# A change to a kernel

A Trainium2 kernel in raw Bass. Each change is traced through the code before it is run; then its result is given, and at the end why.

## The inputs

From the reference program:

~~~python
kernel_name = 'mk_xattn_ffn_d2_seqx_r4_407cd9'
~~~

The reference program's inputs, by name, type and shape:

~~~text
x: float32 [2, 1024, 256]
ctx_1024: float32 [2, 77, 256]
L0_xattn_w_q: float32 [256, 256]
L0_xattn_w_kv: float32 [256, 32]
L0_xattn_w_concat: float32 [256, 256]
L0_ffn_router_w: float32 [8, 256]
L0_ffn_gate_w: float32 [8, 1024, 256]
L0_ffn_up_w: float32 [8, 1024, 256]
L0_ffn_down_w: float32 [8, 256, 1024]
L1_xattn_Wq: float32 [256, 256]
L1_xattn_bq: float32 [256]
L1_xattn_Wk: float32 [256, 256]
L1_xattn_bk: float32 [256]
L1_xattn_Wv: float32 [256, 256]
L1_xattn_bv: float32 [256]
L1_ffn_gate_w: float32 [8, 256]
L1_ffn_w1: float32 [8, 256, 256]
L1_ffn_w2: float32 [8, 256, 256]
L1_ffn_w3: float32 [8, 256, 256]
L1_ffn_w1s: float32 [1, 256, 256]
L1_ffn_w2s: float32 [1, 256, 256]
L1_ffn_w3s: float32 [1, 256, 256]
~~~

## The kernel

This version passes the check below. Parts that the changes do not touch are left out, as marked.

~~~python
import numpy as np
import concourse.bass as bass
from concourse import mybir
from contextlib import ExitStack
P = 128
D = 256
KC = D // P
BATCH, SEQ, NKEY = 2, 1024, 77
NT = BATCH * SEQ // P
GT = 4
NG = NT // GT
GW = GT * P
HEADS, DH = 16, 16
HG = 3
HU = 6
UK = HU * DH
UM = UK + HU
UW = HU * NKEY
KD = 72
NW = -(-UW // P)
NU = NG * HG
HEADS_OF = [min(HU, HEADS - HU * (u % HG)) for u in range(NU)]
BLOCKS_OF = [-(-h * NKEY // P) for h in HEADS_OF]
FIRST = [sum(BLOCKS_OF[:u]) for u in range(NU + 1)]
# ... lines 25 to 28 left out
POOLED = (2, 5, 6, 7)
KP = NKEY + 1
E = 8
# ... lines 32 to 34 left out
ROWS = NT * P
# ... lines 36 to 56 left out
        self.sem, self.base, self.n, self.start = sem, 0, 0, 0
# ... lines 58 to 64 left out
        self.per, self.base, self.n = per, (i - first) * per + self.start, 0
    def leave(self, trips):
        assert self.n == self.per, (self.n, self.per)
        self.base, self.n = self.start + trips * self.per, 0
def build_program(nc, A):
# ... lines 70 to 73 left out
    with ctx:
        sem = lambda name: ctx.enter_context(nc.semaphore(name))
# ... lines 76 to 80 left out
        def sb(name, shape, dt=f32, stack=ctx):
            return stack.enter_context(nc.sbuf_tensor(name, shape, dt))
# ... lines 83 to 96 left out
        ones = sb("ones", [P, P])
# ... lines 98 to 102 left out
        rowm = sb("rowm", [P, NW, HU])
        ctxT = sb("ctxT", [P, KC, BATCH * NKEY])
        wkv = sb("wkv", [P, KC, 2 * DH])
        rw = sb("rw", [P, 2, KC, E])
        rwp = sb("rwp", [P, 2, KC, P // GT])
# ... lines 108 to 115 left out
        x_all = sb("x_all", [P, NT, D])
# ... lines 117 to 125 left out
            d = {k: sb(f"{k}_{n}", shape) for k, shape in (("st", [P, GT, 6]), ("mv", [P, GT, 2]), ("rs", [P, 2, GT]))}
            d.update(x=x, t_hi=t_hi, t_lo=t_lo)
            d.update({k: sem(f"n{n}_{k}") for k in ("var", "rstd", "xn", "mm", "hi", "lo")})
# ... lines 129 to 133 left out
        na = norm_set("a", x_a, sb("t_hi_a", [P, KC, GW], f32r), sb("t_lo_a", [P, KC, GW], f32r))
# ... lines 135 to 178 left out
        w1qT, w1k, w1v, wraw = (xnb[:, GT + KC * k:GT + KC * (k + 1), :] for k in range(4))
        wq_hi, wq_lo = sb("wq_hi", [P, KC, D], f32r, a0), sb("wq_lo", [P, KC, D], f32r, a0)
# ... lines 181 to 183 left out
        q_hi, q_lo = sb("q_hi", [UM, 2 * HG, GW], f32r, a0), sb("q_lo", [UM, 2 * HG, GW], f32r, a0)
# ... lines 185 to 192 left out
        k_hi, k_lo = sb("k_hi", [UM, BATCH, UW], f32r, a0), sb("k_lo", [UM, BATCH, UW], f32r, a0)
# ... lines 194 to 197 left out
        ctx_rep = sb("ctx_rep", [P, KC, BATCH, UW], f32, early)
        wk_rep = sb("wk_rep", [P, KC, UK], f32, early)
        kraw = sb("kraw", [UK, BATCH, UW], f32, early)
# ... lines 201 to 233 left out
        def shared_part(h, g):
            at = slice(0, 2) if g == NG - 1 else slice(2, 4)
            return h[:, at, :, :].rearrange("p q j n -> p q (j n)")
        sgs, hfs = (wr[:, b, :].rearrange("p (c n) -> p c n", c=KC) for b in (4, 5))
        once = [na["x"][:, :, :]] + [b[:, :, :, :].rearrange("p a b n -> p (a b) n") for b in (ye, xr)]
# ... lines 239 to 243 left out
            return ((6, 7), (2, 5))[g][h]
        def landed_late(g, c):
            if g < 2:
# ... lines 247 to 253 stand in the diff
            "wk_ok", "ctx_ok", "kv_mm", "kv_raw", "kv_hi", "kv_lo"))
        ws0_hi, ws0_lo = sem("ws0_hi"), sem("ws0_lo")
        kvg_mm, kp_sb, vg_hi, c0_ok = (sem(n) for n in (
            "kvg_mm", "kp_sb", "vg_hi", "c0_ok"))
        q_mm, q_hs, q_ls, mx_mm, mx_ok, mt_mm, mt_ok, s_mm, p_ex, p_ls, pv_mm = (sem(n) for n in (
            "q_mm", "q_hs", "q_ls", "mx_mm", "mx_ok", "mt_mm", "mt_ok", "s_mm", "p_ex", "p_ls", "pv_mm"))
        dn_ok, dt_mm, rc_ok, wd_ok, bc_mm, rb_ok, a_ok, a_hs, a_ls = (sem(n) for n in ("dn_ok", "dt_mm", "rc_ok", "wd_ok", "bc_mm", "rb_ok", "a_ok", "a_hs", "a_ls"))
        cc_mm, x1_ok, xn_st, ht_mm = (sem(n) for n in ("cc_mm", "x1_ok", "xn_st", "ht_mm"))
        lg_mm, lg_ok = sem("lg_mm"), sem("lg_ok")
        rw_mm, rw_ok, nm0_ok, raw_mm, t32_ok = sem("rw_mm"), sem("rw_ok"), sem("nm0_ok"), sem("raw_mm"), sem("t32_ok")
        r0 = {k: sem(f"r_{k}") for k in ("sub", "exp", "msk", "mm", "hot", "inv", "eid", "tab", "top")}
        r1 = dict(r0)
        FIRST_ROUTE = dict(sub=2, exp=4, msk=2, mm=1, hot=3, inv=1, eid=1, tab=2, top=0)
        def at(r, k):
            return FIRST_ROUTE[k] if r is r1 else 0
        ws_ok, ws_mm, mw_ok = sem("ws_ok"), sem("ws_mm"), sem("mw_ok")
        lt_mm, lt_cp, st_mm, x2d_ok = sem("lt_mm"), sem("lt_cp"), sem("st_mm"), sem("x2d_ok")
        yl_in, x5_ok = [sem(f"yl_in{b}") for b in range(NG)], sem("x5_ok")
        l_max, l_exp, p1_mm, p1_ok, o1_mm, x3_ok, t1_ok, x3n_ok = (sem(n) for n in (
            "l_max", "l_exp", "p1_mm", "p1_ok", "o1_mm", "x3_ok", "t1_ok", "x3n_ok"))
        sgu_mm, ss_ok, shf_ok, sh_hi, sh_lo, sd_mm, so_ok, so_st = (sem(n) for n in (
            "sgu_mm", "ss_ok", "shf_ok", "sh_hi", "sh_lo", "sd_mm", "so_ok", "so_st"))
        def ffn_sems(n):
            d = {k: sem(f"f{n}_{k}") for k in ("w_hi", "w_lo", "xt_mm", "xt_hi", "xt_lo", "gu_mm",
                                               "silu", "h_mul", "h_hi", "h_lo", "d_mm", "y_ok")}
            if n == 0:
                d.update({k: [sem(f"f{n}_{k}{p}") for p in range(2)] for k in ("x_in", "y_st")})
            return d
        f0, f1 = ffn_sems(0), ffn_sems(1)
        x1_in, y1_st = [sem(f"x1_in{k}") for k in range(XRING)], [sem(f"y1_st{k}") for k in range(RING)]
        w_in = [sem(f"w_in_{b}") for b in range(NB0)]
        xs_ok = sem("xs_ok")
        wd_hi, wd_lo = sem("wd_hi"), sem("wd_lo")
        nm_ok, wq_ok = sem("nm_ok"), sem("wq_ok")
        passed = sem("passed")
        block = ctx.enter_context(nc.Block())
        def mm(out, w, x, start, stop):
            return nc.tensor.matmul(out, w, x, start=start, stop=stop, skip_group_check=True)
# ... lines 292 to 327 left out
            return g // (NG // BATCH) if isinstance(g, int) else BATCH - 1
        def b_tile(a, n=E):
# ... lines 330 to 337 stand in the diff
                turns += [("t", HG * g + 2)]
                turns += [("m", GT * (HG * g + 2) + j + 1) for j in range(2)]
            if on:
                turns += [("x", KC * (g + 1) + c + 1) for c in range(KC)]
            if more:
                turns += [("m", GT * (HG * g + 2) + j + 1) for j in range(2, GT)]
            if g == NG:
                turns += [("y", KC * (g - 2) + 1), ("d", HG * g), ("y", KC * (g - 2) + 2)]
# ... lines 346 to 359 left out
            if on:
                turns += [("q", KC * (g + 1) + 2), ("t", HG * g + 4)]
                turns += [("m", GT * (HG * g + 4) + j + 1) for j in range(2)]
            if 1 <= g <= NG:
                turns += [("c", 2 * g - 1)]
            if on:
                turns += [("m", GT * (HG * g + 4) + j + 1) for j in range(2, GT)]
            if 1 <= g <= NG:
                turns += [("c", 2 * g)]
# ... lines 369 to 377 stand in the diff
        turns_w = [(0, b) for b in range(NB0)]
        for t in range(T0):
# ... lines 380 to 399 left out
        def alone(engine):
            engine.sem_inc(passed, 1)
# ... lines 402 to 412 stand in the diff
            sp.dma_start(wraw2[:, :, :], A["wc"]).then_inc(wc_in, 16)
            sp.dma_start(rw[:, :, :, :], A["rw"]).then_inc(wc_in, 16)
            for dst, name in ((w1k, "w1k"), (w1qT, "w1qT"), (w1v, "w1v")):
                sp.dma_start(dst[:, :, :], A[name]).then_inc(l1_in, 16)
            sp.dma_start(bk[:, :], A["bk"]).then_inc(l1_in, 16)
            sp.dma_start(bq[:, :], A["bq"]).then_inc(l1_in, 16)
            sp.dma_start(bv[:, :], A["bv"]).then_inc(l1_in, 16)
            with sp.Fori(0, NG) as g:
                sp.wait_ge(nb["xn"], g + 1)
                sp.dma_start(rows(xn_d, g), nb["x"][:, :, :]).then_inc(xn_st, 16)
                sp.dma_start(rows(xn_d, g + NG), nb["x"][:, :, :]).then_inc(xn_st, 16)
                sp.dma_start(rows(x1_d, g), group(x_all, g)).then_inc(so_st, 16)
            sp.wait_ge(r0["eid"], 1)
            def load0(t, b, e):
                if t:
                    sp.wait_ge(f0["w_lo"], parted(t - 1, b))
                sp.dma_start(wr[:, b, :], A["w0"][ds(e * (NB0 * P) + b * P, P), :]).then_inc(w_in[b], 16)
            expert = {}
            for t, b in turns_w:
                if (t, b) == (1, 0):
                    sp.wait_ge(f0["x_in"][0], moved(0))
# ... lines 434 to 436 left out
            def load_y(y_d, g, landing):
                for c in range(TOP):
                    sp.dma_start(landing(g, c), rows(y_d, c * NG + g)).then_inc(yl_in[g], 16)
            def load_sums(g):
                sp.dma_start(x_all[:, g * GT:(g + 1) * GT, :], rows(x1_d, g)).then_inc(yl_in[g], 16)
            for t in (T0 - 2, T0 - 3):
                sp.wait_ge(f0["y_st"][t % 2], moved(t))
            for g in range(2):
                load_sums(g)
            sp.wait_ge(f0["gu_mm"], G0 * T0)
            for w in range(3):
                sp.dma_start(ws32[w], A["ws"][:, w, :, :]).then_inc(ws_in, 16)
            sp.wait_ge(f0["y_st"][(T0 - 1) % 2], moved(T0 - 1))
# ... lines 450 to 453 left out
            def load1(t, e=None):
                if e is None:
                    e = sp.value_load(eid[1][0:1, SLOT[t]:SLOT[t] + 1], min_val=0, max_val=E - 1)
                for b, (name, n, lo) in enumerate((("w1gu", WB, f1["w_lo"]), ("w1d", WB // 2, wd_lo))):
                    if t >= 2:
                        sp.wait_ge(lo, t - 1)
                    sp.dma_start(wr[:, 2 * (t % 2) + b, 0:n], A[name][ds(e * P, P), :]).then_inc(w_in[2 * (t % 2) + b], 16)
            def store_scaled(g, c):
                last = g == NG - 1
                sp.wait_ge(x3n_ok if last else xs_ok, 2 + c if last else TOP * g + c + 1)
                sp.dma_start(rows(xm_d, c * NG + g), xnb[:, g * GT:(g + 1) * GT, :] if c else once[g][:, :, :]).then_inc(xn_st, 16)
# ... lines 465 to 469 left out
            sp.wait_ge(r1["eid"], at(r1, "eid") + 1)
# ... lines 471 to 477 left out
            sp.wait_ge(wd_lo, T0)
            for t in range(T0 - RING, T0):
                sp.wait_ge(y1_st[t % RING], ring_sum(t, RING))
            for g in range(NG):
                load_y(y1_d, g, landed_late)
            for g in range(NG):
                sp.wait_ge(x5_ok, g + 1)
                sp.dma_start(rows(out_d, g), group(x_all, g)).then_inc(so_st, 16)
            for s, v in ((so_st, 32 * NG), (xn_st, 64 * NG)):
                sp.wait_ge(s, v)
        @block.gpsimd
        def _(pool):
            g = nc.gpsimd
            ch = Count(pool_ch)
            def link(ins):
                ins.then_inc(ch.sem, 1)
                pool.wait_ge(ch.sem, ch.up())
            def root(n, k):
                pool.wait_ge(n["var"], k + 1)
                alone(pool)
                rs = n["rs"][:, k % 2, :]
                link(g.tensor_scalar(rs, n["mv"][:, :, 1], EPS, None, ALU.add))
                g.tensor_tensor(rs, rs, mhalf[:, :], ALU.pow).then_inc(n["rstd"], 1)
            link(g.memset(ones[:, :], 1.0))
            g.affine_select(out=ident[:, :], in_=ones[:, :], compare_op=ALU.is_equal, fill=0.0, base=0,
                            pattern=[[1, P]], channel_multiplier=-1)
            g.memset(mhalf[:, :], -0.5).then_inc(ident_ok, 1)
            link(g.memset(nege[:, :], -1.0))
            g.affine_select(out=nege[:, :], in_=nege[:, :], compare_op=ALU.is_equal, fill=0.0, base=0,
                            pattern=[[-1, HU], [0, NKEY]], channel_multiplier=1).then_inc(const_ok, 1)
            link(g.memset(bd[:, :], 1.0))
            link(g.affine_select(out=bd[:, :], in_=bd[:, :], compare_op=ALU.is_ge, fill=0.0, base=0,
# ... lines 510 to 534 stand in the diff
            g.memset(msk[:, NT, :], 0.0)
            g.tensor_copy(upperb[:, :], upper[:, :])
            io = dict(allow_small_or_imprecise_dtypes=True)
            g.iota(iota_q[:, :, :], pattern=[[1, P], [0, TL]], base=0, channel_multiplier=0, **io)
            g.iota(lane1[:, :], pattern=[[0, 1]], base=1, channel_multiplier=1, **io)
            g.iota(turn_q[:, :, :], pattern=[[NT, TOP], [1, NT]], base=0, channel_multiplier=0, **io)
            g.iota(rank_e[:, :, :], pattern=[[0, NT], [-1, E]], base=E, channel_multiplier=0, **io)
            g.iota(step_b[:, :, :, :], pattern=[[-P, 2], [0, E], [FT, E]], base=P, channel_multiplier=0, **io)
# ... lines 543 to 552 left out
            g.iota(pad2[:, :], pattern=[[0, COLS // 2], [P, 2]], base=NT * P + 1, channel_multiplier=1, **io).then_inc(const_ok, 1)
            def widen(u):
# ... lines 555 to 558 left out
                g.tensor_copy(wide[:, u % 2, :, 0:h * DH].rearrange("p j (h d) -> p j h d", d=DH),
                              rec[:, u % 2, :, 0:h].rearrange("p j (h o) -> p j h o", o=1).to_broadcast([P, GT, h, DH])
# ... lines 561 to 563 left out
                g.tensor_tensor(a_lo[:, k % 2, c, :], a32[:, c, :], a_hi[:, k % 2, c, :], ALU.subtract).then_inc(a_ls, 1)
            pool.wait_ge(const_ok, 5)
            link(g.memset(q_hi[P // 2:UM, 2 * HG - 1, :].bitcast(f32), 0.0))
# ... lines 567 to 573 stand in the diff
                    widen(HG * gr - 2)
                if st == 4 and 1 <= gr < NG:
                    widen(HG * gr - 1)
                if st == 8 and gr < NG:
                    widen(HG * gr)
                if st == 4 and gr + 2 < NG:
                    root(na, gr + 2)
                if st == 2 and gr >= 2:
                    root(nb, gr - 2)
# ... lines 583 to 593 left out
            def gather(t, src, f, col, n, span):
                for half in range(span):
                    alone(pool)
                    pool.indirect_dma_start(xr[:, t % 2, half, :], None, src,
                                            bass.IndirectOffsetOnAxis(ap=gat[n][:, col + half:col + half + 1], axis=0)
                                            ).then_inc(f["x_in"][t % 2], 16)
# ... lines 600 to 609 left out
            for t in range(T0):
                if t + 2 < T0:
                    pool.wait_ge(f0["xt_mm"], t + 1)
                    pool.wait_ge(f0["x_in"][t % 2], moved(t))
# ... lines 614 to 627 left out
                g.tensor_tensor(rs, rs, mhalf[:, :], ALU.pow).then_inc(n["rstd"], 1)
# ... lines 629 to 637 left out
            def last_rows():
                q, mv, rs = NG - 1, mv1["b"], rs1["b"]
# ... lines 640 to 645 left out
                pool.wait_ge(r1["top"], at(r1, "top") + 2)
# ... lines 647 to 663 left out
            pool.wait_ge(r1["tab"], at(r1, "tab") + 1)
# ... lines 665 to 681 left out
            pool.wait_ge(r1["tab"], at(r1, "tab") + 2)
# ... lines 683 to 687 left out
        def _(act):
            s = nc.scalar
            def copy(o, i):
                return s.activation(o, i, ACT.Copy)
            def split_hi(n, k, b0, to=None):
# ... lines 693 to 705 stand in the diff
                for c in range(KC):
                    act.wait_ge(na["mm"], KC * g + c + 1)
                    copy(na["t_hi"][:, c, :], ps[:, bank_of("x", KC * g + c + 1), :]).then_inc(na["hi"], 1)
            def queries_hi(u, piece=0):
# ... lines 710 to 712 left out
                copy(q_hi[to, slot_of(u), :], ps[rows_, bank_of("q", n), :]).then_inc(q_hs, 1)
            def sums(u):
                h = HEADS_OF[u]
                act.wait_ge(pv_mm, FIRST[u + 1])
                if u >= 2:
                    act.wait_ge(dt_mm, u - 1)
                copy(den[0:h, u % 2, :], ps[UK:UK + h, 3 + u % 2, :]).then_inc(dn_ok, 1)
            def shares(u):
# ... lines 721 to 724 left out
                copy(rb[0:k, u % 2, :], ps[0:k, bank_of("d", u + 1), :]).then_inc(rb_ok, 1)
            def outputs_hi(g, c):
# ... lines 727 to 729 left out
                copy(a_hi[:, g % 2, c, :], a32[:, c, :]).then_inc(a_hs, 1)
            def turned(g, parts=range(KC)):
                if g >= 2:
                    act.wait_ge(lt_mm, g - 1)
                for c in parts:
                    act.wait_ge(raw_mm, KC * g + c + 1)
                    copy(t32[:, g % 2, c, :], ps[:, bank_of("y", KC * g + c + 1), :]).then_inc(t32_ok, 1)
            def copy_logits(k, bank_):
                act.wait_ge(lt_mm, k + 1)
                copy(lgT[:, :], ps[:, bank_, 0:P]).then_inc(lt_cp, 1)
            def exponents(r, k):
                act.wait_ge(r["sub"], at(r, "sub") + k + 1)
                ts = chosen(r, k)
                s.activation(ex[:, ts, :], pr[:, ts, :], ACT.Exp).then_inc(r["exp"], 1)
            def block_hi(b):
# ... lines 745 to 754 stand in the diff
                g, st = divmod(b, SG)
                if st == 6 and g + 1 < NG:
                    queries_hi(HG * g + 3)
# ... lines 758 to 787 left out
                if b < NBLK:
                    w = width(UNIT[b], b - FIRST[UNIT[b]])
# ... lines 790 to 792 left out
                    s.activation(p32[0:w, b % 3, :], ps[0:w, b % 2, :], ACT.Exp, scale=DH ** -0.5)
                    if b >= 4:
                        act.wait_ge(pv_mm, b - 3)
                    s.activation(p_hi[0:w, b % 4, :], ps[0:w, b % 2, :], ACT.Exp, scale=DH ** -0.5).then_inc(p_ex, 1)
                if st == 3 and 1 <= g <= NG:
# ... lines 798 to 803 stand in the diff
            exponents(r0, 1)
            act.wait_ge(nm0_ok, 1)
            act.wait_ge(xn_st, 32 * (NG - 1))
            for j in range(GT):
                t = (NG - 1) * GT + j
                ins = s.activation(nb["x"][:, j, :], x_all[:, t, :], ACT.Identity, bias=nm1[:, 0, j:j + 1],
                                   scale=nb["rs"][:, (NG - 1) % 2, j:j + 1])
            ins.then_inc(nb["xn"], 1)
            s.activation(warm[:, :], zpad[:, :], ACT.Silu)
            act.wait_ge(kvg_mm, 1)
            copy(vp32[:, :, :], ps[0:NKEY, 1, :].rearrange("p (b n) -> p b n", b=BATCH)).then_inc(vg_hi, 1)
# ... lines 815 to 824 left out
            def w0_hi(t, b):
                act.wait_ge(w_in[b], 16 * (t + 1))
                copy(w_hi[:, b, :], wr[:, b, :]).then_inc(f0["w_hi"], 1)
# ... lines 828 to 1035 left out
            def tile1(t):
# ... lines 1037 to 1046 left out
                else:
                    act.wait_ge(ht_mm, 2 * SINGLES + SPAN[:t].count(1) + 1)
                    copy(h_hi[:, p, :, 0:P], ps[:, 2 * p + 1, 0:2 * P].rearrange("p (c n) -> p c n", c=2)).then_inc(f1["h_hi"], 1)
# ... lines 1050 to 1058 left out
            act.wait_ge(r1["inv"], at(r1, "inv") + 1)
# ... lines 1060 to 1072 left out
        def _(dve):
            v = nc.vector
            ch = Count(dve_ch)
            def link(ins):
                ins.then_inc(ch.sem, 1)
                dve.wait_ge(ch.sem, ch.up())
            def sub(o, a, b):
                return v.tensor_tensor(o, a, b, ALU.subtract)
            def statistics(n, src):
                alone(dve)
                for j in range(GT):
                    ins = v.bn_stats(n["st"][:, j, :], src(j))
                link(ins)
                alone(dve)
                for j in range(GT):
                    ins = v.bn_aggr(n["mv"][:, j, :], n["st"][:, j, :])
                ins.then_inc(n["var"], 1)
            def normalise(n, k, src):
                dve.wait_ge(n["rstd"], k + 1)
                for j in range(GT):
                    ins = v.tensor_scalar(n["x"][:, j, :], src(j), n["mv"][:, j, 0:1], n["rs"][:, k % 2, j:j + 1],
                                          ALU.subtract, ALU.mult)
                ins.then_inc(n["xn"], 1)
            def split_lo(n, k, b0, to=None):
                d = to or n
                for c in range(KC):
                    dve.wait_ge(n["hi"], KC * k + c + 1)
# ... lines 1100 to 1105 stand in the diff
                          ).then_inc(wk_ok, 1)
            v.memset(zpad[:, :], 0.0)
            v.memset(vraw[:, :, NW - 1, 0:UK], 0.0)
            dve.wait_ge(const_ok, 2)
            dve.wait_ge(kv_mm, 1)
            for b in range(BATCH):
                ins = v.tensor_tensor(kraw[:, b, :].rearrange("p (h k) -> p h k", k=NKEY),
# ... lines 1113 to 1120 stand in the diff
            def block_values(b):
                dve.wait_ge(const_ok, 3)
                dve.wait_ge(kv_mm, b + 2)
# ... lines 1124 to 1130 stand in the diff
                dve.wait_ge(kv_hi, b + 2)
                sub(v_lo[:, b, :, :], vraw[:, b, :, :], v_hi[:, b, :, :]).then_inc(kv_lo, 1)
            def rows_lo(g):
                for c in range(KC):
                    dve.wait_ge(na["hi"], KC * g + c + 1)
                    sub(na["t_lo"][:, c, :], ps[:, bank_of("x", KC * g + c + 1), :], na["t_hi"][:, c, :]
                        ).then_inc(na["lo"], 1)
            def queries_lo(u, piece=0):
                to, c, rows_ = PIECES[u % HG][piece]
                dve.wait_ge(q_hs, parts_done(u) - len(PIECES[u % HG]) + piece + 1)
                sub(q_lo[to, slot_of(u), :], ps[rows_, bank_of("q", KC * (u // HG) + c + 1), :], q_hi[to, slot_of(u), :]
                    ).then_inc(q_ls, 1)
# ... lines 1143 to 1150 left out
            def place_max(u):
                dve.wait_ge(mt_mm, u + 1)
                v.tensor_copy(q_hi[UK:UK + HEADS_OF[u], slot_of(u), :], ps[0:HEADS_OF[u], bank_of("t", u + 1), :]).then_inc(mt_ok, 1)
# ... lines 1154 to 1161 left out
            def widen_sums(u):
# ... lines 1163 to 1165 left out
                v.reciprocal(wide[:, u % 2, :, 0:h * DH].rearrange("p j (h d) -> p j h d", d=DH),
                             ps[:, bank_of("d", u + 1), 0:GT * KD].rearrange("p (j h o) -> p j h o", h=KD, o=1)[:, :, 0:h, :]
                             .to_broadcast([P, GT, h, DH])).then_inc(wd_ok, 1)
            def outputs_lo(k, c):
                dve.wait_ge(a_hs, KC * k + c + 1)
                sub(a_lo[:, k % 2, c, :], a32[:, c, :], a_hi[:, k % 2, c, :]).then_inc(a_ls, 1)
# ... lines 1172 to 1183 left out
            def exceed(r, k):
                ts = chosen(r, k)
                link(v.tensor_reduce(mx[:, ts], lg[:, ts, :], AX.X, ALU.max))
                sub(pr[:, ts, :], lg[:, ts, :], b_tile(mx[:, ts])).then_inc(r["sub"], 1)
            def choose_first(r, k):
                ts = chosen(r, k)
                dve.wait_ge(r["sub"], at(r, "sub") + k + 1)
# ... lines 1191 to 1193 left out
            def choose_second(r, k):
                ts = chosen(r, k)
                dve.wait_ge(r["exp"], at(r, "exp") + k + 1)
# ... lines 1197 to 1213 left out
            def keep_logits(g):
                dve.wait_ge(lg_mm, g + 1)
                dve.wait_ge(nb["rstd"], g + 1)
                v.tensor_tensor(lg[:, g * GT:(g + 1) * GT, :],
                                ps[:, bank_of("l", g + 1), 0:P].rearrange("p (t e) -> p t e", t=GT)[:, :, 0:E],
                                b_tile(nb["rs"][:, g % 2, :]), ALU.mult).then_inc(lg_ok, 1)
            def centre_router():
# ... lines 1221 to 1251 stand in the diff
                    invert_sums(HG * g - 2)
                if st == 4 and 1 <= g < NG:
                    invert_sums(HG * g - 1)
# ... lines 1255 to 1285 left out
                if st == 6 and g + 2 < NG:
                    dve.wait_ge(na["mm"], KC * (g + 2))
# ... lines 1288 to 1295 left out
                if (g, st) in ((NG, 10), (NG + 1, 1)):
# ... lines 1297 to 1300 left out
                        ins = v.bn_stats(nb["st"][:, j, :], tile_of(NG - 1)(j))
                    link(ins)
                    if half:
# ... lines 1304 to 1306 left out
                        ins.then_inc(nb["var"], 1)
# ... lines 1308 to 1320 left out
                    choose_first(r0, 0)
                if st == 2 and g == NG + 1:
# ... lines 1323 to 1328 stand in the diff
                if b == NBLK - 9:
                    dve.wait_ge(l1_in, 96)
                    link(v.tensor_reduce(wq_mean[:, :], w1qT, AX.X, ALU.add))
                    link(v.tensor_scalar(wq_mean[:, :], wq_mean[:, :], 1.0 / D, None, ALU.mult))
                if b == NBLK - 6:
                    for e in range(KC):
                        v.tensor_scalar(w1qT[:, e, :], w1qT[:, e, :], wq_mean[:, e:e + 1], D ** -0.5, ALU.subtract, ALU.mult)
                        ins = v.tensor_copy(bq_rep[:, e, :], bq[:, e:e + 1].to_broadcast([P, P]))
                    ins.then_inc(wq_ok, 1)
            def place(n, r):
                counted = ps[:, (3, 6)[n], 0:(NT + 1) * E].rearrange("p (t e) -> p t e", e=E)
                dve.wait_ge(r["mm"], at(r, "mm") + 1)
# ... lines 1341 to 1417 left out
            v.scalar_tensor_tensor(nm1[:, 0, :], nb["mv"][:, :, 0], -1.0, nb["rs"][:, (NG - 1) % 2, :], ALU.mult, ALU.mult
                                   ).then_inc(nm0_ok, 1)
# ... lines 1420 to 1669 left out
        def _(pe):
            T = nc.tensor
            def transpose_group(n, k, b0):
                pe.wait_ge(n["xn"], k + 1)
                for c in range(KC):
                    for j in range(GT):
                        ins = T.transpose(ps[:, b0 + c, j * P:(j + 1) * P], n["x"][:, j, c * P:(c + 1) * P], ident[:, :])
# ... lines 1677 to 1682 stand in the diff
                ins = mm(ps[0:UK, 0, 0:BATCH * NKEY], wk_rep[:, c, :], ctxT[:, c, :], c == 0, c == KC - 1)
            ins.then_inc(kv_mm, 1)
            def block_rows(b):
                pe.wait_ge(ctx_ok, 1)
# ... lines 1687 to 1696 stand in the diff
                    for c in range(KC):
                        ins = mm(ps[:, 0, e * D:e * D + BATCH * NKEY], w1k[:, c, e * P:(e + 1) * P], ctxT[:, c, :],
                                 c == 0, c == KC - 1)
                ins.then_inc(kvg_mm, 1)
            def layer1_values(batches):
                for b in batches:
                    out = ps[0:NKEY, 1, b * D:(b + 1) * D]
                    mm(out, ones[0:1, 0:NKEY], bv[:, :], True, False)
# ... lines 1705 to 1717 left out
            def turn_rows(g):
                pe.wait_ge(na["xn"], g + 1)
                for c in range(KC):
# ... lines 1721 to 1724 left out
                    ins.then_inc(na["mm"], 1)
            def queries(g, c):
                n = KC * g + c + 1
                pe.wait_ge(na["lo"], KC * (g + 1))
# ... lines 1729 to 1731 left out
            def rough_scores(u, j):
# ... lines 1733 to 1735 left out
                mm(ps[:, bank_of("m", GT * u + j + 1), 0:n], q_hi[0:UK, slot_of(u), j * P:(j + 1) * P],
                   k_hi[0:UK, batch_of(u // HG), 0:n], True, True).then_inc(mx_mm, 1)
# ... lines 1738 to 1777 left out
            def concat(g, half):
# ... lines 1779 to 1782 left out
                for j in range(2):
                    at = slice((2 * half + j) * P, (2 * half + j + 1) * P)
# ... lines 1785 to 1787 left out
            def scores(b):
# ... lines 1789 to 1793 left out
                if j == 0:
                    pe.wait_ge(q_ls, parts_done(u))
                    pe.wait_ge(mt_ok, u + 1)
                out, cols = ps[0:w, b % 2, :], slice(P * j, P * j + w)
                mm(out, k_hi[:, bt, cols], q_hi[:, slot_of(u), :], True, False)
                mm(out, k_lo[:, bt, cols], q_hi[:, slot_of(u), :], False, False)
                mm(out, k_hi[:, bt, cols], q_lo[:, slot_of(u), :], False, True).then_inc(s_mm, 1)
            def values(b):
                u = UNIT[b]
                j = b - FIRST[u]
                w, bt = width(u, j), batch_of(u // HG)
# ... lines 1805 to 1822 stand in the diff
            for j in range(GT):
                rough_scores(0, j)
            queries(0, 1)
# ... lines 1826 to 1835 stand in the diff
                    bank_free(pe, "l", g + 1)
                pe.wait_ge(t32_ok, KC * (L * NG + g + 1))
                for c in range(KC):
                    for j in range(GT):
                        ins = mm(ps[j * (P // GT):(j + 1) * (P // GT), bank_, 0:P], rwp[:, L, c, :], t32[:, g % 2, c, j * P:(j + 1) * P],
# ... lines 1841 to 1846 left out
            def count(r, b, part):
# ... lines 1848 to 1850 left out
                pe.wait_ge(r["msk"], at(r, "msk") + part + 1)
# ... lines 1852 to 1860 left out
            for b in range(SG * (NG + 2)):
# ... lines 1862 to 1867 left out
                    turn_raw(NG - 2, (0,))
                if st == 0 and 1 <= g <= NG:
# ... lines 1870 to 1875 stand in the diff
                    for j in (0, 1):
                        rough_scores(HG * g + 2, 2 * (st - 2) + j)
# ... lines 1878 to 1887 left out
                if st == 4 and g == NG:
                    logits(0, NG - 2, bank_of("l", NG - 1))
                    logits_turned(0, NG - 2, bank_of("l", NG - 1))
                    pe.wait_ge(l1_in, 96)
# ... lines 1892 to 1923 left out
            def invert(r, n, b):
                for c in range(2):
                    pe.wait_ge(r["hot"], at(r, "hot") + c + (1 if r is r1 else 2))
# ... lines 1927 to 2102 left out
            def shared(g, i, parts=range(2)):
# ... lines 2104 to 2112 left out
                at = slice(i * P, (i + 1) * P)
# ... lines 2114 to 2266 left out
def kernel(**inputs):
# ... lines 2268 to 2301 left out
    A = {k: nc.dram_tensor(f"in_{k}", v.shape, _mybir.dt.from_np(v.dtype), kind="ExternalInput").ap()
         for k, v in arrays.items()}
    A["out"] = nc.dram_tensor("out", (ROWS, D), _mybir.dt.float32, kind="ExternalOutput").ap()
# ... lines 2305 to 2307 left out
~~~

## The check

Each version is built for the chip and then run in the instruction-level simulator with its race detector on. The run must end, and the outputs must be finite and agree with the reference within bounds. A version can fail by a data race, a semaphore race, a deadlock, NaN or inf, wrong values, a read of memory that it has not written, or a refusal by the build. The simulator fills memory that was never written with NaN and refuses most reads of bytes that still belong to an earlier tile.

## Change 1, to the kernel above

~~~diff
--- before.py
+++ after.py
@@ -247,7 +247,7 @@
                 return xnb[:, (TOP * g + c) * GT:(TOP * g + c + 1) * GT, :]
             return wr[:, TOP * (g - 2) + c, :].rearrange("p (t d) -> p t d", d=D)
         ps = ctx.enter_context(nc.psum_tensor("ps", [P, 8, 512], f32))
-        x_first, x_in, c_in, w_in0, wc_in, l1_in, ws_in = sem("x_first"), sem("x_in"), sem("c_in"), sem("w_in0"), sem("wc_in"), sem("l1_in"), sem("ws_in")
+        x_first, x_half, x_in, c_in, w_in0, wc_in, l1_in, ws_in = sem("x_first"), sem("x_half"), sem("x_in"), sem("c_in"), sem("w_in0"), sem("wc_in"), sem("l1_in"), sem("ws_in")
         ident_ok, const_ok = sem("ident_ok"), sem("const_ok")
         pool_ch, dve_ch = sem("pool_ch"), sem("dve_ch")
         wk_ok, ctx_ok, kv_mm, kv_raw, kv_hi, kv_lo = (sem(n) for n in (
@@ -330,8 +330,8 @@
             return a.rearrange("p (t o) -> p t o", o=1).to_broadcast([P, a.shape[1], n])
         def b_row(a, n):
             return a.rearrange("p (o e) -> p o e", o=1).to_broadcast([P, n, a.shape[1]])
-        turns = [("x", 1), ("x", 2), ("q", 1)] + [("m", j + 1) for j in range(GT)]
-        turns += [("q", 2), ("t", 1)] + [("m", GT + j + 1) for j in range(GT)]
+        turns = [("x", 1), ("x", 2)] + [("m", j + 1) for j in range(GT)]
+        turns += [("t", 1)] + [("m", GT + j + 1) for j in range(GT)]
         for g in range(NG + 2):
             more, on = g < NG, g + 1 < NG
             if more:
@@ -369,9 +369,11 @@
             if more:
                 turns += [("d", HG * g + 2)]
         def bank_of(kind, n):
+            if kind == "q" and n <= KC:
+                return 5 - n
             return POOLED[turns.index((kind, n)) % len(POOLED)]
         def bank_free(engine, kind, n):
-            k = turns.index((kind, n)) - len(POOLED)
+            k = -1 if kind == "q" and n <= KC else turns.index((kind, n)) - len(POOLED)
             if k >= 0:
                 engine.wait_ge({"x": na["lo"], "q": q_ls, "m": mx_ok, "t": mt_ok, "d": rb_ok, "c": x1_ok,
                                 "y": t32_ok, "l": lg_ok}[turns[k][0]], turns[k][1] * (2 if turns[k][0] == "q" else 1))
@@ -402,11 +404,9 @@
         @block.sync
         def _(sp):
             def load_x(g):
-                sp.dma_start(x_all[:, g * GT:(g + 1) * GT, :], A["x"][:, g * GT:(g + 1) * GT, :]
-                             ).then_inc(x_in if g else x_first, 16)
-            sp.dma_start(ctxT[:, :, :], A["ctxT"]).then_inc(c_in, 16)
-            sp.dma_start(wkv[:, :, :], A["wkv"]).then_inc(c_in, 16)
-            load_x(0)
+                sp.dma_start(x_all[:, g * GT:(g + 1) * GT, :], A["x"][:, g * GT:(g + 1) * GT, :]).then_inc(x_in, 16)
+            sp.dma_start(x_all[:, 0:GT // 2, :], A["x"][:, 0:GT // 2, :]).then_inc(x_first, 16)
+            sp.dma_start(x_all[:, GT // 2:GT, :], A["x"][:, GT // 2:GT, :]).then_inc(x_half, 16)
             sp.dma_start(wraw[:, :, :], A["wq"]).then_inc(w_in0, 16)
             for g in range(1, NG):
                 load_x(g)
@@ -510,25 +510,26 @@
                                  pattern=[[-DH, HU], [0, NKEY]], channel_multiplier=1))
             g.affine_select(out=bd[:, :], in_=bd[:, :], compare_op=ALU.is_ge, fill=0.0, base=DH - 1,
                             pattern=[[DH, HU], [0, NKEY]], channel_multiplier=-1).then_inc(const_ok, 1)
+            link(g.memset(rowm[:, :, :], 1.0))
+            link(g.affine_select(out=rowm[:, :, :], in_=rowm[:, :, :], compare_op=ALU.is_ge, fill=0.0, base=0,
+                                 pattern=[[P, NW], [-NKEY, HU]], channel_multiplier=1))
+            g.affine_select(out=rowm[:, :, :], in_=rowm[:, :, :], compare_op=ALU.is_ge, fill=0.0, base=NKEY - 1,
+                            pattern=[[-P, NW], [NKEY, HU]], channel_multiplier=-1).then_inc(const_ok, 1)
+            pool.wait_ge(const_ok, 3)
+            root(na, 0)
+            pool.wait_ge(na["xn"], 1)
+            link(g.memset(q_hi[P // 2:UM, HG - 1, :].bitcast(f32), 0.0))
+            link(g.memset(k_lo[UK:UM, :, :].bitcast(f32), 0.0))
+            link(g.memset(q_lo[UK:UM, 0:HG, :].bitcast(f32), 0.0))
+            g.memset(q_lo[P // 2:UK, HG - 1, :].bitcast(f32), 0.0).then_inc(const_ok, 1)
+            pool.wait_ge(const_ok, 4)
             pool.wait_ge(c_in, 32)
             for b in range(BATCH):
                 for c in range(KC):
                     ins = g.tensor_copy(ctx_rep[:, c, b, :].rearrange("p (h k) -> p h k", k=NKEY),
                                         ctxT[:, c:c + 1, b * NKEY:(b + 1) * NKEY].to_broadcast([P, HU, NKEY]))
             ins.then_inc(ctx_ok, 1)
-            link(g.memset(rowm[:, :, :], 1.0))
-            link(g.affine_select(out=rowm[:, :, :], in_=rowm[:, :, :], compare_op=ALU.is_ge, fill=0.0, base=0,
-                                 pattern=[[P, NW], [-NKEY, HU]], channel_multiplier=1))
-            g.affine_select(out=rowm[:, :, :], in_=rowm[:, :, :], compare_op=ALU.is_ge, fill=0.0, base=NKEY - 1,
-                            pattern=[[-P, NW], [NKEY, HU]], channel_multiplier=-1).then_inc(const_ok, 1)
-            pool.wait_ge(const_ok, 3)
-            link(g.memset(q_hi[P // 2:UM, HG - 1, :].bitcast(f32), 0.0))
-            link(g.memset(k_lo[UK:UM, :, :].bitcast(f32), 0.0))
-            root(na, 0)
-            pool.wait_ge(na["rstd"], 1)
-            link(g.memset(q_lo[UK:UM, 0:HG, :].bitcast(f32), 0.0))
-            g.memset(q_lo[P // 2:UK, HG - 1, :].bitcast(f32), 0.0).then_inc(const_ok, 1)
-            pool.wait_ge(const_ok, 4)
+            root(na, 1)
             link(g.affine_select(out=upper[:, :], in_=ones[:, :], compare_op=ALU.is_gt, fill=0.0, base=0,
                                  pattern=[[1, P]], channel_multiplier=-1))
             g.tensor_copy(onesb[:, :], ones[:, :])
@@ -567,7 +568,6 @@
             link(g.memset(q_lo[UK:UM, HG:2 * HG, :].bitcast(f32), 0.0))
             link(g.memset(q_lo[P // 2:UK, 2 * HG - 1, :].bitcast(f32), 0.0))
             link(g.memset(den[:, :, :], 0.0))
-            root(na, 1)
             for b in range(SG * (NG + 2)):
                 gr, st = divmod(b, SG)
                 if st == 1 and 1 <= gr <= NG:
@@ -693,13 +693,15 @@
                 for c in range(KC):
                     act.wait_ge(n["mm"], KC * k + c + 1)
                     copy((to or n)["t_hi"][:, c, :], ps[:, b0 + c, :]).then_inc(n["hi"], 1)
+            act.dma_start(ctxT[:, :, :], A["ctxT"]).then_inc(c_in, 16)
+            act.dma_start(wkv[:, :, :], A["wkv"]).then_inc(c_in, 16)
             act.wait_ge(const_ok, 1)
             for b in range(BATCH):
                 copy(k_hi[UK:UM, b, :], nege[:, :])
+            act.wait_ge(w_in0, 16)
+            copy(wq_hi[:, :, :], wraw[:, :, :]).then_inc(ws0_hi, 1)
             act.wait_ge(kv_raw, 1)
             copy(k_hi[0:UK, :, :], kraw[:, :, :]).then_inc(kv_hi, 1)
-            act.wait_ge(w_in0, 16)
-            copy(wq_hi[:, :, :], wraw[:, :, :]).then_inc(ws0_hi, 1)
             def rows_hi(g):
                 if g >= 1:
                     act.wait_ge(q_mm, KC * g)
@@ -745,10 +747,8 @@
                 act.wait_ge(kv_raw, b + 2)
                 copy(v_hi[:, b, :, :], vraw[:, b, :, :]).then_inc(kv_hi, 1)
             rows_hi(0)
-            block_hi(0)
             queries_hi(0)
             queries_hi(1, 0)
-            block_hi(1)
             queries_hi(1, 1)
             queries_hi(2)
             for b in range(SG * (NG + 2)):
@@ -798,6 +798,10 @@
                     outputs_hi(g - 1, 0)
                 if st == 6 and 1 <= g <= NG:
                     outputs_hi(g - 1, 1)
+                if b == 2:
+                    block_hi(0)
+                if b == 4:
+                    block_hi(1)
                 if b == 6:
                     act.wait_ge(wc_in, 16 * 2)
                     copy(wc_hi[:, :, :], wraw2[:, :, :]).then_inc(ws0_hi, 1)
@@ -1100,6 +1104,16 @@
                     sub(d["t_lo"][:, c, :], ps[:, b0 + c, :], d["t_hi"][:, c, :]).then_inc(n["lo"], 1)
             def tile_of(g):
                 return lambda j: x_all[:, ds(g * GT + j, 1), :].rearrange("p a d -> p (a d)")
+            alone(dve)
+            for j in range(GT):
+                if j % (GT // 2) == 0:
+                    dve.wait_ge(x_half if j else x_first, 16)
+                ins = v.bn_stats(na["st"][:, j, :], tile_of(0)(j))
+            link(ins)
+            alone(dve)
+            for j in range(GT):
+                ins = v.bn_aggr(na["mv"][:, j, :], na["st"][:, j, :])
+            ins.then_inc(na["var"], 1)
             dve.wait_ge(c_in, 32)
             v.tensor_copy(wk_rep[:, :, :].rearrange("p c (h d) -> p c h d", d=DH),
                           wkv[:, :, 0:DH].rearrange("p c (o d) -> p c o d", o=1).to_broadcast([P, KC, HU, DH])
@@ -1113,8 +1127,6 @@
                                       ps[0:UK, 0:1, b * NKEY:(b + 1) * NKEY].to_broadcast([UK, HU, NKEY]),
                                       bd[:, :].rearrange("p (h k) -> p h k", k=NKEY), ALU.mult)
             ins.then_inc(kv_raw, 1)
-            dve.wait_ge(x_first, 16)
-            statistics(na, tile_of(0))
             normalise(na, 0, tile_of(0))
             dve.wait_ge(ws0_hi, 1)
             sub(wq_lo[:, :, :], wraw[:, :, :], wq_hi[:, :, :]).then_inc(ws0_lo, 1)
@@ -1124,7 +1136,7 @@
                 for j in range(NW):
                     at, w = (b * NW + j) * DH, min(P, UW - P * j)
                     v.tensor_tensor(vraw[0:w, b, j, 0:UK].rearrange("p (h d) -> p h d", d=DH),
-                                    ps[0:w, 1 + 3 * b:2 + 3 * b, at:at + DH].to_broadcast([w, HU, DH]),
+                                    ps[0:w, 4:5, at:at + DH].to_broadcast([w, HU, DH]),
                                     rowm[0:w, j, :].rearrange("p (h o) -> p h o", o=1).to_broadcast([w, HU, DH]), ALU.mult)
                 v.tensor_copy(vraw[:, b, :, UK:UM], rowm[:, :, :]).then_inc(kv_raw, 1)
             def block_lo(b):
@@ -1221,31 +1233,25 @@
                 v.memset(rwp[:, :, :, E:P // GT], 0.0)
                 dve.wait_ge(rw_mm, 1)
                 for c in range(KC):
-                    ins = v.scalar_tensor_tensor(rwp[:, :, c, 0:E], ps[:, 3, 0:2 * E].rearrange("p (l e) -> p l e", e=E), -1.0 / D,
+                    ins = v.scalar_tensor_tensor(rwp[:, :, c, 0:E], ps[:, 4, 384:384 + 2 * E].rearrange("p (l e) -> p l e", e=E), -1.0 / D,
                                                  rw[:, :, c, :], ALU.mult, ALU.add)
                 ins.then_inc(rw_ok, 1)
-            block_values(0)
             rows_lo(0)
             dve.wait_ge(kv_hi, 1)
-            sub(k_lo[0:UK, :, :], kraw[:, :, :], k_hi[0:UK, :, :])
-            block_lo(0)
-            block_values(1)
+            sub(k_lo[0:UK, :, :], kraw[:, :, :], k_hi[0:UK, :, :]).then_inc(kv_lo, 1)
             dve.wait_ge(x_in, 16 * (NG - 1))
             statistics(na, tile_of(1))
+            dve.wait_ge(const_ok, 4)
             queries_lo(0)
-            queries_lo(1, 0)
             for j in range(GT):
                 top_of(0, j)
-            dve.wait_ge(na["mm"], KC)
-            normalise(na, 1, tile_of(1))
-            dve.wait_ge(const_ok, 4)
+            queries_lo(1, 0)
             place_max(0)
             queries_lo(1, 1)
             queries_lo(2)
-            block_lo(1)
-            centre_router()
             for j in range(GT):
                 top_of(1, j)
+            normalise(na, 1, tile_of(1))
             for b in range(SG * (NG + 2)):
                 g, st = divmod(b, SG)
                 if st == 1 and 1 <= g <= NG:
@@ -1323,6 +1329,14 @@
                     choose_second(r0, 0)
                 if st == 8 and g >= 2 and g != NG:
                     keep_logits(g - 2)
+                if b == 2:
+                    block_values(0)
+                    block_lo(0)
+                if b == 3:
+                    block_values(1)
+                    centre_router()
+                if b == 4:
+                    block_lo(1)
                 if b == 7:
                     dve.wait_ge(ws0_hi, 2)
                     sub(wc_lo[:, :, :], wraw2[:, :, :], wc_hi[:, :, :]).then_inc(ws0_lo, 1)
@@ -1677,6 +1691,11 @@
                     ins.then_inc(n["mm"], 1)
             def w3(wh, wl, xh, xl, cols_w, cols_x):
                 return [(wh[:, c, cols_w], wl[:, c, cols_w], xh[:, c, cols_x], xl[:, c, cols_x]) for c in range(KC)]
+            def first_products(k):
+                for _ in range(k):
+                    mm(ps[:, 1, 0:P], ones[:, :], ones[:, :], True, True)
+            pe.wait_ge(ident_ok, 1)
+            first_products(5)
             pe.wait_ge(c_in, 32)
             pe.wait_ge(wk_ok, 1)
             for c in range(KC):
@@ -1687,10 +1706,9 @@
                 for j in range(NW):
                     at, w = (b * NW + j) * DH, min(P, UW - P * j)
                     for c in range(KC):
-                        ins = mm(ps[0:w, 1 + 3 * b, at:at + DH], ctx_rep[:, c, b, P * j:P * j + w], wkv[:, c, DH:2 * DH],
+                        ins = mm(ps[0:w, 4, at:at + DH], ctx_rep[:, c, b, P * j:P * j + w], wkv[:, c, DH:2 * DH],
                                  c == 0, c == KC - 1)
                 ins.then_inc(kv_mm, 1)
-            pe.wait_ge(ident_ok, 1)
             def layer1_rows():
                 pe.wait_ge(l1_in, 96)
                 for e in range(KC):
@@ -1805,18 +1823,22 @@
                 w = w if w > P // 2 else P
                 pe.wait_ge(p_ls, b + 1)
                 if j == 0 and bt and not batch_of((u - 1) // HG):
-                    pe.wait_ge(kv_lo, 2)
+                    pe.wait_ge(kv_lo, 3)
                 if j == 0 and u >= 2:
                     pe.wait_ge(a_ok, parts_done(u - 2))
                 if b == 0:
+                    pe.wait_ge(kv_lo, 2)
+                    pe.wait_ge(q_ls, 4)
+                if b == FIRST[1]:
+                    pe.wait_ge(kv_raw, 3)
                     pe.wait_ge(rw_ok, 1)
                 out, last = ps[0:UM, 3 + u % 2, :], b == FIRST[u + 1] - 1
                 mm(out, v_hi[0:w, bt, j, :], p_hi[0:w, b % 4, :], j == 0, False)
                 mm(out, v_lo[0:w, bt, j, :], p_hi[0:w, b % 4, :], False, False)
                 mm(out, v_hi[0:w, bt, j, :], p_lo[0:w, b % 4, :], False, last).then_inc(pv_mm, 1)
-            block_rows(0)
+            first_products(10)
             turn_rows(0)
-            block_rows(1)
+            first_products(5)
             pe.wait_ge(ws0_lo, 1)
             queries(0, 0)
             pe.wait_ge(kv_hi, 1)
@@ -1826,10 +1848,11 @@
             turn_max(0)
             for j in range(GT):
                 rough_scores(1, j)
-            pe.wait_ge(wc_in, 16 * 2)
-            for c in range(KC):
-                ins = mm(ps[:, 3, 0:2 * E], ones[:, :], rw[:, :, c, :], c == 0, c == KC - 1)
-            ins.then_inc(rw_mm, 1)
+            def router_sums():
+                pe.wait_ge(wc_in, 16 * 2)
+                for c in range(KC):
+                    ins = mm(ps[:, 4, 384:384 + 2 * E], ones[:, :], rw[:, :, c, :], c == 0, c == KC - 1)
+                ins.then_inc(rw_mm, 1)
             pe.wait_ge(kv_lo, 1)
             def logits(L, g, bank_):
                 if L == 0:
@@ -1870,6 +1893,12 @@
                     turn_sums(HG * g - 2)
                 if st == 1 and g < NG:
                     turn_max(HG * g + 1)
+                if b == 2:
+                    pe.wait_ge(q_ls, 2)
+                    block_rows(0)
+                if b == 3:
+                    block_rows(1)
+                    router_sums()
                 if st == 1 and 1 <= g <= NG:
                     spread(HG * g - 2)
                 if st in (2, 3) and g < NG:
~~~

### Trace

1. Hunks in order.
   - `x_half` semaphore added.
   - `turns` loses ("q",1) and ("q",2).
   - `bank_of` gives those two banks 4 and 3. `bank_free` gives them no wait.
   - SP: `ctxT` and `wkv` loads leave. `x` group 0 splits into two halves on `x_first` and `x_half`.
   - Pool: `rowm`, `root(na, 0)` and the `q_hi`/`k_lo`/`q_lo` memsets precede the `ctx_rep` copies. `root(na, 1)` moves up.
   - ACT: issues the `ctxT`/`wkv` DMAs. `wq_hi` is copied before `k_hi`. `block_hi(0)` and `block_hi(1)` move to b == 2 and b == 4.
   - DVE: group 0 statistics are inlined first. `block_values`, `block_lo` and `centre_router` move to b == 2, 3, 4. Value rows are read from bank 4 only, router sums from bank 4 columns 384 on. `k_lo` gets its own `kv_lo`.
   - PE: `first_products` into bank 1. `block_rows` at b == 2 and 3 into bank 4, `router_sums` at b == 3 into bank 4. `values` gets new waits.

2. Startup inputs. `c_in` still collects two increments of 16, now from ACT, and every printed reader waits 32. The DVE loop waits `x_first` at j = 0 and `x_half` at j = 2, so tiles 0,1 and 2,3 have landed. `x_in` gets NG-1 = 3 loads, and `dve.wait_ge(x_in, 16 * (NG - 1))` asks 48. Closed.

3. Does Pool's `pool.wait_ge(na["xn"], 1)` close a cycle? DVE raises `var`, waits `c_in`, raises `wk_ok`, waits `const_ok` 2 and `kv_mm` 1, then normalises. PE's `kv_mm` 1 needs `ident_ok`, `c_in` and `wk_ok`. Pool raised `const_ok` 1 to 3 and `rstd` 1 before waiting for `xn`. None of these needs `ctx_ok` or `const_ok` 4, so there is no cycle.

4. `const_ok` order is nege 1, bd 2, rowm 3, the zero memsets 4, as before. DVE waits 4 before `queries_lo(0)`, so `q_lo` and `k_lo` zeros precede its later signals. `scores` waits `q_ls` and `mt_ok`, both behind that. Closed for these buffers.

5. `normalise(na, 1, ...)` lost `dve.wait_ge(na["mm"], KC)`. Can it overwrite `na["x"]` while PE transposes it? `rows_lo(0)` precedes it and waits `na["hi"]` 2, which ACT raises only after `na["mm"]` 2. The order survives through ACT.

6. Rotation by hand. The list is x1→2, x2→5, m1→6, m2→7, m3→2, m4→5, t1→6, m5→7, m6→2, m7→5, m8→6.
   - m3 waits `na["lo"]` 1 and m4 waits 2, both from `rows_lo(0)`.
   - t1 waits `mx_ok` 1.
   - m8 waits `mt_ok` 1, from `place_max(0)`, which stands after `queries_lo(1, 0)` and before `top_of(1, j)`.
   - `queries_lo(1, 0)` needs only ACT's copy of query bank c = 0, already produced. No cycle.

7. Banks 3 and 4. Query c = 0 goes to bank 4, c = 1 to bank 3. Four pieces exist: u0, u1 twice, u2. `block_rows(0)` waits `q_ls` 2, so both c = 0 pieces have been read. `values(0)` waits `q_ls` 4 before bank 3. `values(FIRST[1])`, with FIRST[1] = 4, waits `kv_raw` 3 and `rw_ok` 1 before bank 4. Those bounds cover the later full-bank write.

8. Counts for `kv_*`. `kv_mm` is keys 1, rows(0) 2, rows(1) 3. `kv_raw` is 1, 2, 3. `kv_hi` is k 1, v0 2, v1 3. `kv_lo` is k 1, v0 2, v1 3. `values` asks `kv_lo` 2 at b = 0 and 3 at the first batch-1 unit. All agree.

9. Does the new place at b == 2 deadlock? DVE `block_lo(0)` needs ACT's `block_hi(0)`, which follows ACT's exponent for block 2. PE must issue `scores(2)` before `values(0)`. The call lines of the PE loop are left out. ACT's four-deep `p_hi` and its wait `pv_mm, b - 3` allow the needed lag, but the exact place is not printed. No finding.

10. `first_products` reads `ones`, whose memset is linked before the increment of `ident_ok`. Bank 1 columns 0:128 are only scratch there. PE later reuses bank 1 itself for scores. Closed.

11. Bank 4 between PE and DVE at b == 3. NW = 4 and DH = 16, so `block_rows(0)` writes columns 0..63, `block_rows(1)` columns 64..127, router sums 384..399 (2*E = 16). PE runs `block_rows(1)`, whose last matmul raises `kv_mm` to 3, then immediately `router_sums()`. That waits only `pe.wait_ge(wc_in, 16 * 2)`, a DMA count unrelated to DVE. DVE's `block_values(1)` waits `kv_mm` at b + 2 = 3 and then reads `ps[0:w, 4:5, at:at + DH]`. So the read is released exactly when PE may begin writing `ps[:, 4, 384:...]`.

12. Is there an order behind step 11? `rw_mm` is waited only in `centre_router`, after `block_values(1)`. `kv_raw` 3 is waited by PE only at `b == FIRST[1]`, after `router_sums`. Nothing printed orders the four DVE reads against the two router matmuls. The bytes are disjoint, so values are not harmed by overwriting, and `start` clears bits rather than data. The Trainium skill's PSUM page, however, says a TensorE write and a VectorE read of one bank and quadrant collide even at disjoint columns, raising an error and giving wrong read data. All quadrants are shared: the router matmul writes 128 partitions and DVE reads up to 128.

13. The neighbouring pair: `block_rows(1)` writes bank 4 while DVE's `block_values(0)` may still read it. `block_rows` waits `ctx_ok` 1 only. Whether some left-out wait between b = 2 and b = 3 covers `block_values(0)` cannot be read. The pair of step 11 has no gap in which such a wait could stand, since `block_rows(1)` and `router_sums()` are adjacent. Before the change these three results lay in banks 1, 4 and 3.

14. The `early` buffers: `ctx_rep` is read by PE later than before, at b == 2 and 3. Which later tensor shares its bytes is left out, so this stays an open risk of the same class.

15. Weighing: counts, startup waits and the rotation close. The unordered PE write and DVE read of bank 4 in steps 11 and 12 is a PSUM bank conflict on the printed lines, met at b == 3. The remaining doubt is whether the detector judges by bank or by bytes, and whether the two overlap there. The forecast is a data race of the bank kind.

Verdict before the run: it fails with a data race (chance of passing: 42 in 100).

### Result

The version failed with a data race.

~~~text
PsumBankConflict: PSUM bank conflict (core 0): DVE READ(ps) and the earlier PE WRITE(ps) both use PSUM bank 4, partitions 0-31, and nothing orders them: the earlier instruction is PE instruction #101 and engine DVE is only synchronized with PE instructions through #99.
Prior Instruction I-6986 :  PE Matmult out=[dt.float32@ps_set+2432:[[4096, 128], [1, 16]]] in=[dt.float32@rw_set+8:[[32, 128], [16, 2], [1, 8]], dt.float32@ones_set:[[128, 128], [1, 128]]] start_tensor_calc=False stop_tensor_calc=True tile_size=(128, 128) tile_position=(0, 0)  update:S[rw_mm]++1
Current Instruction I-5002 : DVE TensorTensor wait:S[kv_mm]>=3 out=[dt.float32@vraw_set+408:[[816, 128], [1, 96]]] in=[dt.float32@ps_set+2112:[[4096, 128], [0, 6], [1, 16]], dt.float32@rowm_set:[[24, 128], [1, 6], [0, 16]]] op=AluOpType.mult 
~~~

## Trying a fix

Step 11 found this: PE #101 raises `rw_mm` in bank 4, while the DVE read waits only `kv_mm` >= 3, reaching #99. Both router matmuls must precede that increment; calling `router_sums()` first does it without a PE wait on DVE's turn.

~~~diff
--- before.py
+++ after.py
@@ -1898,6 +1898,6 @@
                     block_rows(0)
                 if b == 3:
+                    router_sums()
                     block_rows(1)
-                    router_sums()
                 if st == 1 and 1 <= g <= NG:
                     spread(HG * g - 2)
~~~

`kv_mm` 3 now follows every bank 4 write of this turn, and the next one, in `values(4)`, waits `kv_raw` 3 and `rw_ok` 1. Counts stay the same, and `wc_in` needs only DMAs. The router matmuls must also follow `block_values(0)`; the run reached #101 without a complaint about that read, so the wait for `kv_lo` 2 in `values(0)`, whose call is left out, likely orders it. The later use of `ctx_rep` bytes is the main risk of a hidden second fault. Chance of passing: 77 in 100.

The patched version passed the check.

The pass confirms the cause, and the patch cures the fault; the patched version was not run on a chip. "Both router matmuls must precede that increment" is too strong: a PE wait for the DVE read before the router writes would also order the pair, if it closed no cycle. `block_rows(1)` now also waits for `wc_in` 32. The order after `block_values(0)` was a guess at left-out lines; the check reported no conflict there.

## Why change 1 failed

The rule goes by bank and quadrant, as the Trainium skill's PSUM page states: disjoint columns do not separate a TensorE write from a VectorE read. Before the change, value rows lay in banks 1 and 4 and router sums in bank 3, so separate banks protected the pair.

On a chip (not run) an actual overlap raises PSUM_COLLISION and can give the reader wrong data, by that page, so this is more than a checker's objection.

The trace in hindsight. The forecast was right, by the true cause. Steps 11 and 12 decided it.

Step 1 errs in "`wq_hi` is copied before `k_hi`": the `k_hi[UK:UM, b, :]` copies still come first; only `k_hi[0:UK, :, :]` follows. Nothing rested on it.

Step 15's doubt whether the detector judges "by bank or by bytes" is settled: by bank.

Steps 9, 13 and 14 rested on left-out lines. The patched version keeps the placements of 9 and 14, so neither fails there in the simulator. It adds no wait for the pair of step 13 and still passes, so the wait for `kv_lo` 2 in `values(0)`, whose call is left out, likely orders that pair.

To carry over. When a change moves several small matmul results into one PSUM bank, check that a signal VectorE has waited for by the time of its read comes after every TensorE write to that bank and quadrant issued before the next wait on that reader, even where the columns are disjoint.
